# A change to a kernel

A Trainium2 kernel in raw Bass. Each change is traced through the code before it is run; then its result is given, and at the end why.

## The kernel

This version passes the check below. Lines that stand in the diff are not repeated here, as marked.

~~~python
from contextlib import ExitStack
import concourse.bass as bass
from concourse import mybir
ALU = mybir.AluOpType
ACT = mybir.ActivationFunctionType
AX = mybir.AxisListType
# ... lines 7 to 13 stand in the diff
    SCALE = float(D) ** -0.5
    assert DT == 2 and ST == 2 and B % 2 == 0 and B >= 6
    BROW = {n: i for i, n in enumerate(("bp", "bq1", "bk1", "bq2", "bk2", "bv"))}
    x_rows = x.rearrange("b (p t) d -> b p (t d)", t=ST)
    out_rows = out.rearrange("b (p t) d -> b p (t d)", t=ST)
    with ExitStack() as ctx:
        def sb(name, shape, dt=F32):
            return ctx.enter_context(nc.sbuf_tensor(name, shape, dt))
        def ps(name, shape):
            return ctx.enter_context(nc.psum_tensor(name, shape, F32))
        def sem(name):
            return ctx.enter_context(nc.semaphore(name))
        we_in = sb("we_in", [P, DT, D])
        wu_in = sb("wu_in", [P, DT, D])
        wp_in = sb("wp_in", [P, DT, D])
        wq1_in = sb("wq1_in", [P, DT, D])
        wk1_in = sb("wk1_in", [P, DT, D])
# ... lines 31 to 42 stand in the diff
        g2T = sb("g2T", [P, DT, D])
        m_h = sb("m_h", [P, DT, D], F32R)
        m_l = sb("m_l", [P, DT, D], F32R)
        zw_h = sb("zw_h", [P, DT, 2 * D], F32R)
        zw_l = sb("zw_l", [P, DT, 2 * D], F32R)
        condT = sb("condT", [P, DT, B])
        warm = sb("warm", [P, 2])
        biasT = sb("biasT", [P, DT, len(BROW)])
        uT = sb("uT", [P, DT, B])
        rT = sb("rT", [P, DT, B])
        aT = sb("aT", [P, DT, B])
        kappaT = sb("kappaT", [P, DT, B])
        a_kappa = sb("a_kappa", [P, DT, B])
        gT = sb("gT", [P, B, DT])
        q1T = sb("q1T", [P, DT, B])
        q1_k1 = sb("q1_k1", [P, DT, B])
        cT = sb("cT", [P, DT, B])
        rowT = sb("rowT", [P, DT, B])
        w_row = sb("w_row", [B, D])
        row = sb("row", [B, D])
        rows_flat = sb("rows_flat", [33, B, D])
        row_all = sb("row_all", [P, B, D])
        w_all = sb("w_all", [P, B, D])
        a_kappa_col = sb("a_kappa_col", [P, B])
        a1_neg = sb("a1_neg", [P, B])
        a1_diff = sb("a1_diff", [P, B])
        a1_exp = sb("a1_exp", [P, B])
        a1_sum = sb("a1_sum", [P, B])
        a1_rec = sb("a1_rec", [P, B])
        alpha_p1 = sb("alpha_p1", [P, B])
# ... lines 73 to 78 stand in the diff
        t_l = sb("t_l", [P, DT, S], F32R)
        v_h = sb("v_h", [P, ST, D], F32R)
        v_l = sb("v_l", [P, ST, D], F32R)
        x_w = sb("x_w", [P, ST, D])
        shift = sb("shift", [P, 2, ST])
        neg_max = sb("neg_max", [P, ST])
        neg_top = sb("neg_top", [P, ST])
        exp_bias = sb("exp_bias", [P, ST])
        e_nat = sb("e_nat", [P, ST, S])
        den = sb("den", [P, ST])
        r_den = sb("r_den", [P, ST])
        a_nat = sb("a_nat", [P, ST, S])
# ... lines 91 to 125 stand in the diff
        m_ps = t_ps
        def pieces(bank):
            flat = bank[:].rearrange("p t n -> p (t n)")
# ... lines 129 to 137 stand in the diff
            return slice(i, i + 1) if isinstance(i, int) else bass.ds(i, 1)
        def bias_of(name, t):
            return biasT[:, t, BROW[name]:BROW[name] + 1]
        block = ctx.enter_context(nc.Block())
        WARM_UP = 16
        RUNS = [(0, 4), (4, 18), (18, B)]
        @block.sync
# ... lines 145 to 164 stand in the diff
            sp.wait_ge(prep_sb["w_row"], 1)
            sp.dma_start(rows_flat[32:33], w_row[:]).then_inc(w_moved, 16)
            load(2, 0)
            sp.wait_ge(prep_sb["row"], 1)
            sp.dma_start(rows_flat[0:1], row[:]).then_inc(row_moved, 16)
            load(3, 1)
            load(4, 0)
            store(0, 0)
            with sp.Fori(2, B - 4, 2) as i:
                for n in range(2):
                    load(i + (n + 3), (n + 1) % 2)
                    store(i + (n - 1), (n + 1) % 2)
            for i in range(B - 4, B):
                if i + 3 < B:
                    load(i + 3, (i + 1) % 2)
                store(i - 1, (i + 1) % 2)
            for s in range(ST):
                sp.wait_ge(o_done, B + s)
                sp.dma_start(out_rows[B - 1][:, s * D:(s + 1) * D], o_sb[:, 1, s, :]).then_inc(o_stored[1], 16)
            sp.wait_ge(o_stored[0], 16 * (B // 2))
            sp.wait_ge(o_stored[1], 16 * (B // 2 + ST - 1))
        @block.gpsimd
        def _(pool):
            nc.gpsimd.memset(ident[:], 0.0).then_inc(eye_zero, 1)
            pool.wait_ge(eye_zero, 1)
            nc.gpsimd.affine_select(out=ident[:], in_=ident[:], compare_op=ALU.not_equal, fill=1.0,
                                    base=0, pattern=[[-1, P]], channel_multiplier=1).then_inc(eye_made, 1)
            nc.gpsimd.memset(eye[:], 0.0).then_inc(eye_zero, 1)
            pool.wait_ge(eye_zero, 2)
# ... lines 194 to 205 stand in the diff
            def weight_product(dst, lhs, rhs):
                for t in range(DT):
                    for c in range(DT):
                        last = mm(dst[:, t, :], lhs[:, c, t * P:(t + 1) * P], rhs[:, c, :], start=(c == 0), stop=(c == DT - 1))
                return last
            def vector_product(dst, terms):
                for t in range(DT):
                    steps = [(w[:, c, t * P:(t + 1) * P], vT[:, c, :]) for w, vT in terms for c in range(DT)]
                    for n, (w, vT) in enumerate(steps):
                        last = mm(dst[:, t, :], w, vT, start=(n == 0), stop=(n == len(steps) - 1))
                return last
            def feature_sum(dst, products):
# ... lines 218 to 245 stand in the diff
            pe.wait_ge(ld["wq2"], 16)
            weight_product(g1_ps, wq2_in, wT).then_inc(prep_pe["g1"], 1)
            pe.wait_ge(prep_sb["u"], 1)
            pe.wait_ge(ld["wu"], 16)
# ... lines 250 to 257 stand in the diff
            pe.wait_ge(prep_sb["g1"], 1)
            pe.wait_ge(prep_sb["g2"], 1)
            weight_product(m_ps, g1T, g2T).then_inc(prep_pe["m"], 1)
            pe.wait_ge(prep_sb["a_kappa"], 1)
            for c in range(DT):
# ... lines 263 to 268 stand in the diff
                steps = [(l, r, c) for c in range(2) for l, r in ((l_h, r_h), (l_h, r_l), (l_l, r_h))]
                for n, (l, r, c) in enumerate(steps):
                    last = mm(dst, l(c), r(c), start=(first and n == 0), stop=(n == len(steps) - 1), skip_group_check=True)
                return last
            def queries(slot):
                for e in range(DT):
                    c0 = slice(e * P, (e + 1) * P)
                    last = split_product(t_ps[:, e, :], lambda c: m_h[:, c, c0], lambda c: m_l[:, c, c0],
                                         lambda c: x_h[:, slot, c, :], lambda c: x_l[:, slot, c, :])
                last.then_inc(t_done, 1)
            def scores(slot):
                for s in range(ST):
                    c0 = slice(s * P, (s + 1) * P)
                    last = split_product(s_ps[:, s, :], lambda c: t_h[:, c, c0], lambda c: t_l[:, c, c0],
                                         lambda c: x_h[:, slot, c, :], lambda c: x_l[:, slot, c, :])
                last.then_inc(s_done, 1)
            def values(slot, s):
                c0 = slice(s * P, (s + 1) * P)
                return split_product(vo_ps[:, slot, s, :], lambda c: x_h[:, slot, c, c0], lambda c: x_l[:, slot, c, c0],
                                     lambda c: zw_h[:, c, :], lambda c: zw_l[:, c, :])
            def mix(slot):
                for s in range(ST):
                    c0 = slice(s * P, (s + 1) * P)
                    last = split_product(vo_ps[:, slot, s, D:2 * D], lambda c: a_h[:, c, c0], lambda c: a_l[:, c, c0],
                                         lambda c: v_h[:, c, :], lambda c: v_l[:, c, :], first=False)
                last.then_inc(av_done, 1)
            def a_transpose():
                for k in range(ST):
                    for s in range(ST):
                        last = nc.tensor.transpose(at_ps[:, k, s * P:(s + 1) * P], a_nat[:, s, k * P:(k + 1) * P], ident[:])
                last.then_inc(at_done, 1)
            def step(i, slot, but=()):
                other = 1 - slot
                pe.wait_ge(tl_done, i + 1)
                scores(slot)
                if "o" not in but:
# ... lines 305 to 311 stand in the diff
                mix(other)
# ... lines 313 to 327 stand in the diff
            pe.wait_ge(tl_done, 1)
            scores(0)
            pe.wait_ge(prep_sb["w_row"], 1)
            pe.wait_ge(ld["wq1"], 16)
            vector_product(q1_ps, [(wq1_in, condT)])
            pe.wait_ge(ld["wk1"], 16)
            vector_product(k1_ps, [(wk1_in, condT)])
            vector_product(c_ps, [(wv_in[:, 0], condT), (wv_in[:, 1], rT)]).then_inc(prep_pe["heads"], 1)
            for n in ("zh", "zl", "wh", "wl"):
                pe.wait_ge(prep_sb[n], 1)
# ... lines 338 to 344 stand in the diff
            for c in range(DT):
                last = nc.tensor.transpose(row_ps[:, c * P:(c + 1) * P], rowT[:, c, :], ident[:])
            last.then_inc(prep_pe["row"], 1)
# ... lines 348 to 360 stand in the diff
            values(1, 0)
            values(1, 1).then_inc(v_done, 1)
            pe.wait_ge(vl_done, B - 1)
            pe.wait_ge(al_done, B - 1)
            mix(0)
            pe.wait_ge(a_done, B)
            for k in range(ST):
                for s in range(ST):
                    last = nc.tensor.transpose(tail_ps[k][:, s * P:(s + 1) * P], a_nat[:, s, k * P:(k + 1) * P], ident[:])
                last.then_inc(at_done, 1)
            pe.wait_ge(vl_done, B)
            for k in range(ST):
                pe.wait_ge(al_done, B + k)
                for s in range(ST):
                    c0 = slice(s * P, (s + 1) * P)
                    for n, (a, v) in enumerate(((a_h, v_last_h), (a_h, v_last_l), (a_l, v_last_h))):
                        last = mm(vo_ps[:, 1, s, D:2 * D], a[:, k, c0], v[:, k, :], start=False,
                                  stop=(k == ST - 1 and n == 2), skip_group_check=True)
                    if k == ST - 1:
                        last.then_inc(av_done, 1)
# ... lines 381 to 396 stand in the diff
            activation(warm[:, 1:2], ident[:, 0:1], ACT.Exp)
            act.wait_ge(prep_sb["wnat"], 1)
# ... lines 399 to 406 stand in the diff
                    last = activation(t_h[:, e, :], t_ps[:, e, :], ACT.Identity, bias=gT[:, i, e:e + 1])
                last.then_inc(th_done, 1)
            def exponent(i):
                act.wait_ge(bias_done, i + 1)
                for s in range(ST):
                    last = activation(e_nat[:, s, :], s_ps[:, s, :], ACT.Exp, bias=exp_bias[:, s:s + 1],
                                      accum_out=den[:, s:s + 1])
                last.then_inc(e_done, 1)
            def normalise(i):
                act.wait_ge(rden_done, i + 1)
                for s in range(ST):
# ... lines 418 to 433 stand in the diff
            act.wait_ge(prep_sb["sums"], 1)
            activation(a1_exp[:], a1_diff[:], ACT.Exp).then_inc(prep_sb["a1_exp"], 1)
            act.wait_ge(prep_sb["p1_columns"], 1)
            normalise(0)
            t_high(1)
# ... lines 439 to 447 stand in the diff
                normalise(i)
                if "x" not in but:
                    t_high(i + 1)
            step(1, 1)
            with act.Fori(2, B - 2, 2) as i:
                step(i, 0)
                step(i + 1, 1)
            step(B - 2, 0)
            step(B - 1, 1, ("x",))
            act.wait_ge(v_done, B)
            copy(v_last_h, vo_ps[:, 1, :, 0:D]).then_inc(vh_done, 1)
            for k in range(ST):
                act.wait_ge(at_done, B + k)
                copy(a_h[:, k, :], tail_ps[k]).then_inc(ah_done, 1)
        @block.vector
        def _(dve):
# ... lines 464 to 472 stand in the diff
                    last = stt(out=t_l[:, e, :], in0=t_ps[:, e, :], scalar=gT[:, i, e:e + 1],
                               in1=t_h[:, e, :].bitcast(F32), op0=ALU.add, op1=ALU.subtract)
                last.then_inc(tl_done, 1)
            def a_low(i):
                dve.wait_ge(ah_done, i + 1)
                low(a_l[:], at_ps[:], a_h[:]).then_inc(al_done, 1)
            def v_low(i, slot):
                dve.wait_ge(vh_done, i + 1)
                low(v_l[:], vo_ps[:, slot, :, 0:D], v_h[:]).then_inc(vl_done, 1)
            def shifts(i, slot):
                dve.wait_ge(x_loaded[slot], (i - slot) * 8 + 16)
                for s in range(ST):
                    last = stt(out=x_w[:, s, :], in0=x_nat[:, slot, s, :], scalar=1.0, in1=w_all[:, one(i), :].rearrange("p o n -> p (o n)"),
                               op0=ALU.mult, op1=ALU.mult, accum_out=shift[:, slot, s:s + 1])
                last.then_inc(shift_done, 1)
            def maximum(i):
                dve.wait_ge(s_done, i + 1)
                nc.vector.tensor_reduce(neg_max[:], s_ps[:], AX.X, ALU.max, negate=True).then_inc(max_done, 1)
            def exponent_bias(i, slot):
                dve.wait_ge(shift_done, i + 1)
                dve.wait_ge(max_done, i + 1)
                stt(out=neg_top[:], in0=neg_max[:], scalar=a_kappa_col[:, one(i)], in1=shift[:, slot, :],
                    op0=ALU.subtract, op1=ALU.subtract).then_inc(top_done, 1)
                dve.wait_ge(top_done, i + 1)
                stt(out=exp_bias[:], in0=neg_top[:], scalar=a_kappa_col[:, one(i)], in1=shift[:, slot, :],
                    op0=ALU.add, op1=ALU.add).then_inc(bias_done, 1)
            def denominator(i):
                dve.wait_ge(e_done, i + 1)
                nc.vector.reciprocal(r_den[:], den[:]).then_inc(rden_done, 1)
            def output(j, slot, wait=True):
                dve.wait_ge(av_done, j + 1)
                if wait:
                    dve.wait_ge(o_stored[slot], (j - slot) * 8)
# ... lines 506 to 513 stand in the diff
            dve.wait_ge(prep_pe["rT"], 1)
            nc.vector.tensor_copy(rT[:], rT_ps).then_inc(prep_sb["rT"], 1)
# ... lines 516 to 527 stand in the diff
            low(m_l[:], m_ps[:], m_h[:]).then_inc(prep_sb["ml"], 1)
            dve.wait_ge(prep_pe["g"], 1)
# ... lines 530 to 536 stand in the diff
            shifts(0, 0)
            maximum(0)
            dve.wait_ge(prep_sb["g"], 1)
            exponent_bias(0, 0)
            dve.wait_ge(prep_pe["heads"], 1)
            for t in range(DT):
                last = ts(q1T[:, t, :], q1_ps[:, t, :], bias_of("bq1", t), None, ALU.add)
            last.then_inc(prep_sb["q1"], 1)
            for t in range(DT):
                ts(cT[:, t, :], c_ps[:, t, :], bias_of("bv", t), None, ALU.add)
            dve.wait_ge(prep_sb["q1"], 1)
            for t in range(DT):
                last = stt(out=q1_k1[:, t, :], in0=k1_ps[:, t, :], scalar=bias_of("bk1", t), in1=q1T[:, t, :],
                           op0=ALU.add, op1=ALU.mult)
            last.then_inc(prep_sb["heads"], 1)
            denominator(0)
            dve.wait_ge(prep_pe["sums"], 1)
            ts(a1_neg[:], a1_ps, -SCALE, None, ALU.mult).then_inc(prep_sb["a1_neg"], 1)
            dve.wait_ge(prep_sb["a1_neg"], 1)
            stt(out=a1_diff[:], in0=a1_ps, scalar=SCALE, in1=a1_neg[:], op0=ALU.mult, op1=ALU.add)\
                .then_inc(prep_sb["sums"], 1)
            dve.wait_ge(prep_sb["a1_exp"], 1)
            ts(a1_sum[:], a1_exp[:], float(S), None, ALU.mult).then_inc(prep_sb["a1_sum"], 1)
            dve.wait_ge(prep_sb["a1_sum"], 1)
            nc.vector.reciprocal(a1_rec[:], a1_sum[:]).then_inc(prep_sb["a1_rec"], 1)
            dve.wait_ge(prep_sb["a1_rec"], 1)
            dve.wait_ge(ld["alpha"], 16)
            stt(out=alpha_p1[:], in0=a1_exp[:], scalar=alpha_in[:], in1=a1_rec[:], op0=ALU.mult, op1=ALU.mult)\
                .then_inc(prep_sb["alpha_p1"], 1)
            dve.wait_ge(prep_sb["alpha_p1"], 1)
            ts(neg_alpha_p1[:], alpha_p1[:], -1.0, None, ALU.mult)
            ts(a_row_sum[:], alpha_p1[:], -float(S), 1.0, ALU.mult, ALU.add).then_inc(prep_sb["p1_columns"], 1)
            dve.wait_ge(prep_sb["p1_columns"], 1)
            for t in range(DT):
                last = tt(cT[:, t, :], cT[:, t, :], a_row_sum[:], ALU.mult)
            last.then_inc(prep_sb["c_scaled"], 1)
            dve.wait_ge(prep_sb["c_scaled"], 1)
            tt(rowT[:], cT[:], rT[:], ALU.add).then_inc(prep_sb["rowT"], 1)
            dve.wait_ge(prep_pe["row"], 1)
            nc.vector.tensor_copy(row[:], row_ps).then_inc(prep_sb["row"], 1)
            t_low(1)
# ... lines 578 to 585 stand in the diff
                denominator(i)
                if "x" not in but:
                    shifts(i + 1, 1 - slot)
                if "row" in but:
                    dve.wait_ge(row_spread, 1)
                output(i - 1, 1 - slot, "first" not in but)
                if "x" not in but:
                    t_low(i + 1)
            step(1, 1, ("first", "row"))
            step(2, 0, ("first",))
            dve.wait_ge(w_spread, len(RUNS))
            step(3, 1)
            dve.wait_ge(row_spread, len(RUNS))
            with dve.Fori(4, B - 2, 2) as i:
                step(i, 0)
                step(i + 1, 1)
            step(B - 2, 0)
            step(B - 1, 1, ("x",))
            dve.wait_ge(vh_done, B)
            low(v_last_l, vo_ps[:, 1, :, 0:D], v_last_h).then_inc(vl_done, 1)
            for k in range(ST):
                dve.wait_ge(ah_done, B + k)
                low(a_l[:, k, :], tail_ps[k], a_h[:, k, :]).then_inc(al_done, 1)
            dve.wait_ge(o_stored[1], (B - 2) * 8)
# ... lines 610 to 618 stand in the diff
    from concourse import mybir as _mybir
    from concourse.bass_utils import run_bass_kernel_spmd as _run
# ... lines 621 to 627 stand in the diff
        args.append(nc.dram_tensor(f"in_{name}", a.shape, _mybir.dt.from_np(a.dtype), kind="ExternalInput").ap())
    out = nc.dram_tensor("out_0", arrays["in_x"].shape, _mybir.dt.float32, kind="ExternalOutput").ap()
    build(nc, *args, out)
    r = _run(nc, [arrays], core_ids=[0])
    return r.results[0]["out_0"]
~~~

## The check

Each version is built for the chip and then run in the instruction-level simulator with its race detector on. The run must end, and the outputs must be finite and agree with the reference within bounds. A version can fail by a data race, a semaphore race, a deadlock, NaN or inf, wrong values, a read of memory that it has not written, or a refusal by the build. The simulator fills memory that was never written with NaN and refuses most reads of bytes that still belong to an earlier tile.

## Change 1, to the kernel above

~~~diff
--- before.py
+++ after.py
@@ -7,7 +7,7 @@
 F32 = mybir.dt.float32
 F32R = mybir.dt.float32r
 P = 128
-def build(nc, x, cond, Wul, Wp, Wq1, Wq2, Wk1, Wk2, Wv, alpha, biases, out):
+def build(nc, x, Wul, Wp, Wq1, Wq2, Wk1, Wk2, Wv, alpha, x_columns, we_columns, cond_columns, bias_columns, out):
     B, S, D = x.shape
     DT = D // P
     ST = S // P
@@ -31,12 +31,12 @@
         wq2_in = sb("wq2_in", [P, DT, D])
         wk2_in = sb("wk2_in", [P, DT, D])
         wv_in = sb("wv_in", [P, 2, DT, D])
-        cond_in = sb("cond_in", [B, D])
-        bias_in = sb("bias_in", [len(BROW), D])
+        weT_in = sb("weT_in", [P, DT, D])
         alpha_in = sb("alpha_in", [P, 1])
         ident = sb("ident", [P, P])
         eye = sb("eye", [P, DT, D])
         ones = sb("ones", [P, P])
+        zeros = sb("zeros", [P, DT, S])
         wT = sb("wT", [P, DT, D])
         w_nat = sb("w_nat", [P, DT, D])
         g1T = sb("g1T", [P, DT, D])
@@ -73,6 +73,7 @@
         neg_alpha_p1 = sb("neg_alpha_p1", [P, B])
         a_row_sum = sb("a_row_sum", [P, B])
         x_nat = sb("x_nat", [P, 2, ST, D])
+        x_col = sb("x_col", [P, 2, DT, S])
         x_h = sb("x_h", [P, 2, DT, S], F32R)
         x_l = sb("x_l", [P, 2, DT, S], F32R)
         t_h = sb("t_h", [P, DT, S], F32R)
@@ -91,35 +92,37 @@
         a_h = sb("a_h", [P, ST, S], F32R)
         a_l = sb("a_l", [P, ST, S], F32R)
         o_sb = sb("o_sb", [P, 2, ST, D])
-        xt_ps = ps("xt_ps", [P, DT, S])
         t_ps = ps("t_ps", [P, DT, S])
         s_ps = ps("s_ps", [P, ST, S])
         at_ps = ps("at_ps", [P, ST, S])
+        at_last_ps = ps("at_last_ps", [P, 2 * S])
         vo_ps = ps("vo_ps", [P, 2, ST, 2 * D])
-        tail_ps = (at_ps[:, 0, :], xt_ps[:, 0, :])
+        tail_ps = (at_ps[:, 0, :], at_last_ps[:, 0:S])
         v_last_h, v_last_l = x_h[:, 0], x_l[:, 0]
-        ld = {n: sem("ld_" + n) for n in ("we", "wu", "wp", "wq1", "wk1", "wq2", "wk2", "wv", "cond", "bias", "alpha")}
+        ld = {n: sem("ld_" + n) for n in ("we", "weT", "wu", "wp", "wq1", "wk1", "wq2", "wk2", "wv", "cond", "bias", "alpha")}
         x_loaded = [sem("x_loaded0"), sem("x_loaded1")]
+        xc_loaded = [sem("xc_loaded0"), sem("xc_loaded1")]
         eye_zero = sem("eye_zero")
         eye_made = sem("eye_made")
         ones_made = sem("ones_made")
-        prep_pe = {n: sem("pe_" + n) for n in ("cond", "wT", "u", "rT", "g1", "g2", "a_kappa", "m", "z", "g", "w_row",
+        zeros_made = sem("zeros_made")
+        prep_pe = {n: sem("pe_" + n) for n in ("u", "rT", "g1", "g2", "a_kappa", "m", "z", "g", "w_row",
                                                "heads", "sums", "row")}
-        prep_sb = {n: sem("sb_" + n) for n in ("cond", "wT", "wnat", "u", "rT", "g1", "g2", "a_kappa", "products", "mh", "ml",
+        prep_sb = {n: sem("sb_" + n) for n in ("wT", "wnat", "u", "rT", "g1", "g2", "a_kappa", "products", "mh", "ml",
                                                "zh", "zl", "wh", "wl", "g", "w_row", "q1", "heads", "a1_neg", "sums", "a1_exp",
                                                "a1_sum", "a1_rec", "alpha_p1", "p1_columns", "c_scaled", "rowT", "row")}
         w_moved = sem("w_moved")
         row_moved = sem("row_moved")
         w_spread = sem("w_spread")
         row_spread = sem("row_spread")
-        xt_done, t_done, s_done, v_done, at_done, av_done = (sem(n) for n in ("xt_done", "t_done", "s_done", "v_done", "at_done", "av_done"))
-        xh_done, th_done, e_done, a_done, vh_done, ah_done = (
-            sem(n) for n in ("xh_done", "th_done", "e_done", "a_done", "vh_done", "ah_done"))
-        xl_done, tl_done, shift_done, max_done, top_done, bias_done, rden_done, vl_done, al_done, o_done = (
-            sem(n) for n in ("xl_done", "tl_done", "shift_done", "max_done", "top_done", "bias_done", "rden_done",
+        xh_done, xs_done = sem("xh_done"), sem("xs_done")
+        t_done, s_done, v_done, at_done, av_done = (sem(n) for n in ("t_done", "s_done", "v_done", "at_done", "av_done"))
+        th_done, e_done, a_done, vh_done, ah_done = (
+            sem(n) for n in ("th_done", "e_done", "a_done", "vh_done", "ah_done"))
+        tl_done, shift_done, max_done, top_done, bias_done, rden_done, vl_done, al_done, o_done = (
+            sem(n) for n in ("tl_done", "shift_done", "max_done", "top_done", "bias_done", "rden_done",
                              "vl_done", "al_done", "o_done"))
         o_stored = [sem("o_stored0"), sem("o_stored1")]
-        wT_ps = vo_ps[:, 0, 0, :].rearrange("p (t n) -> p t n", t=DT)
         g1_ps = vo_ps[:, 0, 1, :].rearrange("p (t n) -> p t n", t=DT)
         g2_ps = vo_ps[:, 1, 0, :].rearrange("p (t n) -> p t n", t=DT)
         z_ps = vo_ps[:, 1, 1, :].rearrange("p (t n) -> p t n", t=DT)
@@ -129,9 +132,8 @@
             return [flat[:, n:n + DT * B].rearrange("p (t b) -> p t b", t=DT) for n in range(0, flat.shape[1], DT * B)]
         u_ps, rT_ps, a_ps, kappa_ps, g_ps = pieces(s_ps)[:5]
         a_kappa_ps = pieces(s_ps)[5][:, 0, :]
-        condT_ps, q1_ps, k1_ps, c_ps = pieces(at_ps)[:4]
-        a1_ps = pieces(at_ps)[4][:, 0, :]
-        biasT_ps = pieces(at_ps)[5][:, :, 0:len(BROW)]
+        q1_ps, k1_ps, c_ps = pieces(at_ps)[:3]
+        a1_ps = pieces(at_ps)[3][:, 0, :]
         w_ps = at_ps[0:B, 0, :]
         row_ps = at_ps[0:B, 0, :]
         def one(i):
@@ -145,20 +147,26 @@
         def _(sp):
             def weight(dst, src, name):
                 sp.dma_start(dst, src.rearrange("(t p) n -> p t n", p=P)).then_inc(ld[name], 16)
-            weight(we_in[:], Wul[D:2 * D, :], "we")
-            weight(wp_in[:], Wp, "wp")
+            def load_x(j, slot):
+                sp.dma_start(x_nat[:, slot].rearrange("p t d -> p (t d)"), x_rows[j]).then_inc(x_loaded[slot], 16)
+            def load_xc(j, slot):
+                sp.dma_start(x_col[:, slot], x_columns[j]).then_inc(xc_loaded[slot], 16)
+            sp.dma_start(weT_in[:], we_columns).then_inc(ld["weT"], 16)
             weight(wq2_in[:], Wq2, "wq2")
             weight(wk2_in[:], Wk2, "wk2")
-            weight(wu_in[:], Wul[0:D, :], "wu")
-            for b in range(2):
-                sp.dma_start(x_nat[:, b].rearrange("p t d -> p (t d)"), x_rows[b]).then_inc(x_loaded[b], 16)
+            load_xc(0, 0)
+            weight(we_in[:], Wul[D:2 * D, :], "we")
             sp.dma_start(wv_in[:].rearrange("p h t n -> p (h t) n"), Wv.rearrange("(a p) n -> p a n", p=P)).then_inc(ld["wv"], 16)
+            load_x(0, 0)
+            load_xc(1, 1)
+            load_x(1, 1)
             weight(wq1_in[:], Wq1, "wq1")
             weight(wk1_in[:], Wk1, "wk1")
             def load(j, slot):
-                sp.wait_ge(xt_done, j - 1)
+                sp.wait_ge(xs_done, j - 1)
+                load_xc(j, slot)
                 sp.wait_ge(shift_done, j - 1)
-                sp.dma_start(x_nat[:, slot].rearrange("p t d -> p (t d)"), x_rows[j]).then_inc(x_loaded[slot], 16)
+                load_x(j, slot)
             def store(j, slot):
                 sp.wait_ge(o_done, j + 1)
                 sp.dma_start(out_rows[j], o_sb[:, slot].rearrange("p t d -> p (t d)")).then_inc(o_stored[slot], 16)
@@ -194,12 +202,33 @@
             nc.gpsimd.affine_select(out=eye[:], in_=eye[:], compare_op=ALU.not_equal, fill=1.0,
                                     base=0, pattern=[[P, DT], [-1, D]], channel_multiplier=1).then_inc(eye_made, 1)
             nc.gpsimd.memset(ones[:], 1.0).then_inc(ones_made, 1)
+            def split(j, slot, wait=True):
+                pool.wait_ge(xc_loaded[slot], (j - slot) * 8 + 16)
+                if wait:
+                    pool.wait_ge(v_done, j - 1)
+                nc.gpsimd.tensor_tensor(x_h[:, slot], x_col[:, slot], zeros[:], ALU.add).then_inc(xh_done, 1)
+                pool.wait_ge(xh_done, j + 1)
+                nc.gpsimd.tensor_tensor(x_l[:, slot], x_col[:, slot], x_h[:, slot].bitcast(F32), ALU.subtract).then_inc(xs_done, 1)
+            def spread(partition, dst, run, done, splits):
+                b0, b1 = RUNS[run]
+                pool.wait_ge(xs_done, splits)
+                nc.gpsimd.partition_broadcast(dst[:, b0:b1, :], rows_flat[partition:partition + 1, b0:b1, :]).then_inc(done, 1)
+                pool.wait_ge(done, run + 1)
+            nc.gpsimd.memset(zeros[:], 0.0).then_inc(zeros_made, 1)
+            pool.wait_ge(zeros_made, 1)
+            split(0, 0, False)
+            split(1, 1, False)
             pool.wait_ge(w_moved, 16)
-            for b0, b1 in RUNS:
-                nc.gpsimd.partition_broadcast(w_all[:, b0:b1, :], rows_flat[32:33, b0:b1, :]).then_inc(w_spread, 1)
+            for run in range(len(RUNS)):
+                spread(32, w_all, run, w_spread, 2)
+            split(2, 0)
             pool.wait_ge(row_moved, 16)
-            for b0, b1 in RUNS:
-                nc.gpsimd.partition_broadcast(row_all[:, b0:b1, :], rows_flat[0:1, b0:b1, :]).then_inc(row_spread, 1)
+            for run in range(len(RUNS)):
+                spread(0, row_all, run, row_spread, 3 + run)
+                split(3 + run, (3 + run) % 2)
+            with pool.Fori(6, B, 2) as j:
+                split(j, 0)
+                split(j + 1, 1)
         @block.tensor
         def _(pe):
             mm = nc.tensor.matmul
@@ -218,28 +247,10 @@
                 for c in range(DT):
                     last = mm(dst, ones[:], products[:, c, :], start=(c == 0), stop=(c == DT - 1))
                 return last
-            def x_transpose(j, slot):
-                for d in range(DT):
-                    for s in range(ST):
-                        last = nc.tensor.transpose(xt_ps[:, d, s * P:(s + 1) * P], x_nat[:, slot, s, d * P:(d + 1) * P], ident[:])
-                last.then_inc(xt_done, 1)
             pe.wait_ge(eye_made, 1)
             for n in range(WARM_UP):
                 nc.tensor.transpose(vo_ps[:, 1, 1, 0:P], ident[:], ident[:])
             pe.wait_ge(ld["cond"], 16)
-            for c in range(DT):
-                nc.tensor.transpose(condT_ps[:, c, :], cond_in[:, c * P:(c + 1) * P], ident[0:B, 0:B])
-            pe.wait_ge(ld["bias"], 16)
-            for c in range(DT):
-                last = nc.tensor.transpose(biasT_ps[:, c, :], bias_in[:, c * P:(c + 1) * P], ident[0:len(BROW), 0:len(BROW)])
-            last.then_inc(prep_pe["cond"], 1)
-            pe.wait_ge(ld["we"], 16)
-            for c in range(DT):
-                for e in range(DT):
-                    last = nc.tensor.transpose(wT_ps[:, c, e * P:(e + 1) * P], we_in[:, e, c * P:(c + 1) * P], ident[:])
-            last.then_inc(prep_pe["wT"], 1)
-            pe.wait_ge(ones_made, 1)
-            pe.wait_ge(prep_sb["cond"], 1)
             pe.wait_ge(ld["wp"], 16)
             vector_product(u_ps, [(wp_in, condT)]).then_inc(prep_pe["u"], 1)
             pe.wait_ge(prep_sb["wT"], 1)
@@ -250,8 +261,6 @@
             vector_product(rT_ps, [(wu_in, uT)]).then_inc(prep_pe["rT"], 1)
             pe.wait_ge(ld["wk2"], 16)
             weight_product(g2_ps, wk2_in, wT).then_inc(prep_pe["g2"], 1)
-            pe.wait_ge(x_loaded[0], 16)
-            x_transpose(0, 0)
             pe.wait_ge(prep_sb["rT"], 1)
             vector_product(a_ps, [(wq2_in, rT)])
             vector_product(kappa_ps, [(wk2_in, rT)]).then_inc(prep_pe["a_kappa"], 1)
@@ -263,6 +272,7 @@
                 last = mm(w_ps, kappaT[:, c, :], g1T[:, c, :], start=(c == 0), stop=(c == DT - 1))
             last.then_inc(prep_pe["w_row"], 1)
             vector_product(g_ps, [(g2T, aT)])
+            pe.wait_ge(ones_made, 1)
             pe.wait_ge(prep_sb["products"], 1)
             feature_sum(a_kappa_ps, a_kappa).then_inc(prep_pe["g"], 1)
             def split_product(dst, l_h, l_l, r_h, r_l, first=True):
@@ -305,7 +315,7 @@
                     pe.wait_ge(o_done, i - 1)
                 values(slot, 0)
                 if "t" not in but:
-                    pe.wait_ge(xl_done, i + 2)
+                    pe.wait_ge(xs_done, i + 2)
                     queries(other)
                 pe.wait_ge(vl_done, i)
                 pe.wait_ge(al_done, i)
@@ -313,15 +323,10 @@
                 values(slot, 1).then_inc(v_done, 1)
                 pe.wait_ge(a_done, i + 1)
                 a_transpose()
-                if "xt" not in but:
-                    pe.wait_ge(x_loaded[slot], (i - slot) * 8 + 32)
-                    x_transpose(i + 2, slot)
             pe.wait_ge(prep_sb["mh"], 1)
             pe.wait_ge(prep_sb["ml"], 1)
-            pe.wait_ge(xl_done, 1)
+            pe.wait_ge(xs_done, 1)
             queries(0)
-            pe.wait_ge(x_loaded[1], 16)
-            x_transpose(1, 1)
             pe.wait_ge(ld["wv"], 16)
             weight_product(z_ps, wT, wv_in[:, 1]).then_inc(prep_pe["z"], 1)
             pe.wait_ge(prep_sb["g"], 1)
@@ -338,7 +343,7 @@
             values(0, 0)
             pe.wait_ge(prep_sb["heads"], 1)
             feature_sum(a1_ps, q1_k1).then_inc(prep_pe["sums"], 1)
-            pe.wait_ge(xl_done, 2)
+            pe.wait_ge(xs_done, 2)
             queries(1)
             values(0, 1).then_inc(v_done, 1)
             pe.wait_ge(prep_sb["rowT"], 1)
@@ -348,13 +353,11 @@
             pe.wait_ge(prep_sb["row"], 1)
             pe.wait_ge(a_done, 1)
             a_transpose()
-            pe.wait_ge(x_loaded[0], 32)
-            x_transpose(2, 0)
             step(1, 1, ("o",))
             with pe.Fori(2, B - 2, 2) as i:
                 step(i, 0)
                 step(i + 1, 1)
-            step(B - 2, 0, ("xt",))
+            step(B - 2, 0)
             pe.wait_ge(tl_done, B)
             scores(1)
             pe.wait_ge(o_done, B - 2)
@@ -381,16 +384,15 @@
         @block.scalar
         def _(act):
             copy, activation = nc.scalar.copy, nc.scalar.activation
-            act.dma_start(cond_in[:], cond).then_inc(ld["cond"], 16)
-            act.dma_start(bias_in[:], biases).then_inc(ld["bias"], 16)
+            act.dma_start(condT[:], cond_columns).then_inc(ld["cond"], 16)
+            act.dma_start(biasT[:], bias_columns).then_inc(ld["bias"], 16)
+            act.dma_start(wp_in[:], Wp.rearrange("(t p) n -> p t n", p=P)).then_inc(ld["wp"], 16)
+            act.dma_start(wu_in[:], Wul[0:D, :].rearrange("(t p) n -> p t n", p=P)).then_inc(ld["wu"], 16)
             act.dma_start(alpha_in[:], alpha.rearrange("(a n) -> a n", a=1).to_broadcast([P, 1])).then_inc(ld["alpha"], 16)
             act.wait_ge(eye_made, 1)
             activation(warm[:, 0:1], ident[:, 0:1], ACT.Gelu)
-            act.wait_ge(prep_pe["cond"], 1)
-            copy(biasT[:], biasT_ps)
-            copy(condT[:], condT_ps).then_inc(prep_sb["cond"], 1)
             act.wait_ge(prep_pe["u"], 1)
-            act.wait_ge(prep_sb["cond"], 1)
+            act.wait_ge(ld["bias"], 16)
             for t in range(DT):
                 last = activation(uT[:, t, :], u_ps[:, t, :], ACT.Gelu, bias=bias_of("bp", t))
             last.then_inc(prep_sb["u"], 1)
@@ -399,8 +401,6 @@
             copy(zw_h[:, :, D:2 * D], w_nat[:]).then_inc(prep_sb["wh"], 1)
             act.wait_ge(prep_pe["g2"], 1)
             copy(g2T[:], g2_ps).then_inc(prep_sb["g2"], 1)
-            def x_high(slot):
-                copy(x_h[:, slot], xt_ps[:]).then_inc(xh_done, 1)
             def t_high(i):
                 act.wait_ge(t_done, i + 1)
                 for e in range(DT):
@@ -418,16 +418,12 @@
                     last = activation(a_nat[:, s, :], e_nat[:, s, :], ACT.Identity, bias=neg_alpha_p1[:, one(i)],
                                       scale=r_den[:, s:s + 1])
                 last.then_inc(a_done, 1)
-            act.wait_ge(xt_done, 1)
-            x_high(0)
             act.wait_ge(prep_pe["m"], 1)
             copy(m_h[:], m_ps[:]).then_inc(prep_sb["mh"], 1)
             act.wait_ge(prep_pe["w_row"], 1)
             copy(w_row[:], w_ps).then_inc(prep_sb["w_row"], 1)
             act.wait_ge(prep_sb["g"], 1)
             t_high(0)
-            act.wait_ge(xt_done, 2)
-            x_high(1)
             act.wait_ge(prep_pe["z"], 1)
             copy(zw_h[:, :, 0:D], z_ps).then_inc(prep_sb["zh"], 1)
             exponent(0)
@@ -439,9 +435,6 @@
             def step(i, slot, but=()):
                 act.wait_ge(at_done, i)
                 copy(a_h[:], at_ps[:]).then_inc(ah_done, 1)
-                if "x" not in but:
-                    act.wait_ge(xt_done, i + 2)
-                    x_high(1 - slot)
                 act.wait_ge(v_done, i)
                 copy(v_h[:], vo_ps[:, 1 - slot, :, 0:D]).then_inc(vh_done, 1)
                 exponent(i)
@@ -464,9 +457,6 @@
             tt, ts, stt = nc.vector.tensor_tensor, nc.vector.tensor_scalar, nc.vector.scalar_tensor_tensor
             def low(dst, src, high):
                 return tt(dst, src, high.bitcast(F32), ALU.subtract)
-            def x_low(i, slot):
-                dve.wait_ge(xh_done, i + 1)
-                low(x_l[:, slot], xt_ps[:], x_h[:, slot]).then_inc(xl_done, 1)
             def t_low(i):
                 dve.wait_ge(th_done, i + 1)
                 for e in range(DT):
@@ -506,8 +496,9 @@
                 tt(o_sb[:, slot], vo_ps[:, slot, :, D:2 * D], row_all[:, one(j), :].to_broadcast([P, ST, D]),
                    ALU.add).then_inc(o_done, 1)
             dve.wait_ge(eye_made, 2)
-            dve.wait_ge(prep_pe["wT"], 1)
-            tt(wT[:], wT_ps, eye[:], ALU.add).then_inc(prep_sb["wT"], 1)
+            dve.wait_ge(ld["weT"], 16)
+            tt(wT[:], weT_in[:], eye[:], ALU.add).then_inc(prep_sb["wT"], 1)
+            dve.wait_ge(ld["we"], 16)
             tt(w_nat[:], we_in[:], eye[:], ALU.add).then_inc(prep_sb["wnat"], 1)
             dve.wait_ge(prep_pe["g1"], 1)
             ts(g1T[:], g1_ps, SCALE, None, ALU.mult).then_inc(prep_sb["g1"], 1)
@@ -516,12 +507,11 @@
             dve.wait_ge(prep_sb["wh"], 1)
             low(zw_l[:, :, D:2 * D], w_nat[:], zw_h[:, :, D:2 * D]).then_inc(prep_sb["wl"], 1)
             dve.wait_ge(prep_pe["a_kappa"], 1)
-            dve.wait_ge(prep_sb["cond"], 1)
+            dve.wait_ge(ld["bias"], 16)
             for t in range(DT):
                 ts(aT[:, t, :], a_ps[:, t, :], bias_of("bq2", t), SCALE, ALU.add, ALU.mult)
                 last = ts(kappaT[:, t, :], kappa_ps[:, t, :], bias_of("bk2", t), None, ALU.add)
             last.then_inc(prep_sb["a_kappa"], 1)
-            x_low(0, 0)
             dve.wait_ge(prep_sb["a_kappa"], 1)
             tt(a_kappa[:], aT[:], kappaT[:], ALU.mult).then_inc(prep_sb["products"], 1)
             dve.wait_ge(prep_sb["mh"], 1)
@@ -530,7 +520,6 @@
             nc.vector.tensor_copy(a_kappa_col[:], a_kappa_ps)
             nc.vector.tensor_copy(gT[:].rearrange("p b t -> p t b"), g_ps).then_inc(prep_sb["g"], 1)
             t_low(0)
-            x_low(1, 1)
             dve.wait_ge(prep_sb["zh"], 1)
             low(zw_l[:, :, 0:D], z_ps, zw_h[:, :, 0:D]).then_inc(prep_sb["zl"], 1)
             dve.wait_ge(w_spread, 1)
@@ -578,8 +567,6 @@
             shifts(1, 1)
             def step(i, slot, but=()):
                 a_low(i - 1)
-                if "x" not in but:
-                    x_low(i + 1, 1 - slot)
                 maximum(i)
                 exponent_bias(i, slot)
                 v_low(i - 1, 1 - slot)
@@ -610,9 +597,11 @@
             for s in range(ST):
                 dve.wait_ge(av_done, B + s)
                 tt(o_sb[:, 1, s, :], vo_ps[:, 1, s, D:2 * D], row_all[:, B - 1, :], ALU.add).then_inc(o_done, 1)
-_INS = ["x", "cond_1024", "L0_cond_weight_matrix", "L0_cond_W_proj", "L1_cond_Wq1", "L1_cond_Wq2", "L1_cond_Wk1",
-        "L1_cond_Wk2", "L1_cond_Wv", "L1_cond_alpha"]
+_INS = ["x", "L0_cond_weight_matrix", "L0_cond_W_proj", "L1_cond_Wq1", "L1_cond_Wq2", "L1_cond_Wk1", "L1_cond_Wk2",
+        "L1_cond_Wv", "L1_cond_alpha"]
 _BIASES = ["L0_cond_b_proj", "L1_cond_bq1", "L1_cond_bk1", "L1_cond_bq2", "L1_cond_bk2", "L1_cond_bv"]
+def _columns(a):
+    return a.T.reshape(a.shape[1] // P, P, a.shape[0]).transpose(1, 0, 2)
 def kernel(**inputs):
     import numpy as _np
     import concourse.bacc as _bacc
@@ -621,7 +610,12 @@
     nc = _bacc.Bacc("TRN2", target_bir_lowering=False, num_devices=1)
     arrays, args = {}, []
     laid_out = {name: inputs[name] for name in _INS}
-    laid_out["biases"] = _np.stack([_np.asarray(inputs[name]) for name in _BIASES])
+    x = _np.asarray(inputs["x"])
+    b, s, d = x.shape
+    laid_out["x_columns"] = x.reshape(b, P, s // P, d // P, P).transpose(0, 4, 3, 2, 1).reshape(b, P, d // P, s)
+    laid_out["we_columns"] = _columns(_np.asarray(inputs["L0_cond_weight_matrix"])[d:])
+    laid_out["cond_columns"] = _columns(_np.asarray(inputs["cond_1024"]))
+    laid_out["bias_columns"] = _columns(_np.stack([_np.asarray(inputs[name]) for name in _BIASES]))
     for name, a in laid_out.items():
         a = _np.ascontiguousarray(a)
         arrays[f"in_{name}"] = a
~~~

### Trace

1. Hunks in order.
- `build` arguments: `cond` and `biases` go; `x_columns`, `we_columns`, `cond_columns` and `bias_columns` come.
- SBUF: `cond_in` and `bias_in` go; `weT_in`, `zeros` and `x_col` come.
- PSUM: `xt_ps` goes, `at_last_ps` comes, and `tail_ps[1]` moves to it.
- Semaphores: `xt_done`, `xl_done` and the `cond`/`wT` handshakes go; `xs_done`, `xc_loaded`, `zeros_made` and `ld["weT"]` come. The `at_ps` pieces are renumbered.
- sync: `load_x`/`load_xc`, a new initial order, and a gate on `xs_done`.
- gpsimd: `split`, `spread`, and a loop from 6 to B.
- tensor: transposes removed, `xl_done` becomes `xs_done`, and the `ones_made` wait moves.
- scalar and vector: `x_high` and `x_low` removed; `condT` and `biasT` come by DMA; `wT` comes from `weT_in`.
- host: layouts.

2. Space. DT = ST = 2 and P = 128 give D = S = 256. PSUM: `t_ps`, `s_ps`, `at_ps` and `at_last_ps` take 2 KiB each and `vo_ps` 2·2·512·4 = 8 KiB, so 16 KiB in all, which is the eight banks the Trainium skill gives in its PSUM page. SBUF grows by 2 + 2 + 4 KiB less two 1 KiB rows, about 6 KiB, which is small.

3. Are the host layouts those the transposes made? The old one gave `xt[dp, d, t*128+p] = x[2p+t, d*128+dp]`. The new reshape has axes (b, p, t, dc, dp), and `transpose(0, 4, 3, 2, 1)` gives (b, dp, dc, t, p), flattened to t*128+p: equal. `_columns` gives `[p, c, row] = a[row, c*128+p]`. The old `wT[cp, c, e*128+ep] = We[e*128+ep, c*128+cp]`: equal, and likewise for cond and biases. The order of `_INS` followed by the four layouts matches `build`'s signature.

4. Who writes the moved reads? `condT` is written by a DMA on `ld["cond"]`, and PE waits 16 before `u_ps`. `biasT` is on `ld["bias"]`; ACT waits before the Gelu, DVE before `aT`, and all later `bias_of` reads on DVE follow. `weT_in` and `we_in` each have a wait before `wT` and `w_nat`, and `eye_made` 2 comes first. `wp` and `wu` keep their names and PE waits. `ones_made` still precedes the first `feature_sum`. No remaining line uses a deleted name.

5. Pool `split`, first trips. `zeros` is waited for by `zeros_made`. j=0: `xc_loaded[0]` ≥ 16; the add writes `x_h[:, 0]`, then `pool.wait_ge(xh_done, 1)`, then the subtract increments `xs_done` to 1. That wait also covers the skill's GpSimd warning that consecutive Pool instructions are no barrier. j=1: `xc_loaded[1]` ≥ 16. j=2: (2-0)*8+16 = 32; j=3: 32; j=4 and 5: 48; j=6: 64. Both operands are SBUF, shapes [128,2,256] each, and the outputs are the same F32R buffers as before. Elementwise add and subtract are work GpSimd does, with no PSUM operand. The result equals the old high/low split provided the F32R output rounds on this engine as on ACT; no printed line denies it.

6. Does Pool overwrite `x_h` while PE still reads? Split j replaces j-2 and waits `v_done` ≥ j-1. Step i=j-2 issues `values(slot, 1).then_inc(v_done, 1)` as its last use of that slot, after `scores`, `values(slot, 0)`, and `queries(slot)` one step earlier. The value is then j-1. j=2: `values(0, 1)` gives 1. j=B-1: `v_done` B-2, from step B-3. The gate is exact.

7. `x_col` and `x_nat` reuse. `load(j)` waits `xs_done` ≥ j-1, meaning split j-2 ended, and that split's subtract followed the completed add. `x_nat` has only `shifts` as reader now, guarded by `shift_done` ≥ j-1. Two DMAs on one semaphore: `load_xc(2)` goes out only after `xs_done` 1, which followed the wait for 16, so the increments never mix; slot 1 likewise through `xs_done` 2.

8. Can the queue orders deadlock? Pool: splits 0 and 1 need only initial loads, then `w_moved`. That needs `w_row`, which PE makes before `queries(0)`. `spread(32, ...)` runs with `xs_done` 2. Split 2 needs `load(2, 0)`, whose `load_xc` needs only `xs_done` 1 after the `w_row` DMA, and `v_done` 1. `v_done` 1 needs `xs_done` 2: present.
Then `row_moved`: SP first finishes `load(2, 0)`, whose `shift_done` 1 needs `w_spread` 1: given. The row chain on PE and DVE needs no third split.

9. Middle trips. `spread` run 0 waits `xs_done` 3, true after split 2. Split 3 needs `load(3, 1)` (`xs_done` 2, `shift_done` 2 from `shifts(1, 1)`) and `v_done` 2; PE step 1 needs `xs_done` 3 and `o_done` not at all. Split 4 needs `shift_done` 3 only through later SP order; DVE step 1 supplies it before its `row_spread` 1 wait. `v_done` 3 comes from step 2, which needs `xs_done` 4 and `o_done` 1; run 0 of the rows suffices. DVE's wait for `row_spread` 3 follows step 3, whose `t_low(4)` needs split 4; the third `spread` follows split 4 on Pool and waits for nothing from DVE. Split 5 needs `load(5, 1)`: `xs_done` 4 and `shift_done` 4 (DVE step 2), after `store(0, 0)` with `o_done` 1. No cycle.

10. Last trips. SP's loop ends with loads B-3 and B-2; the tail loads B-1. Pool's loop ends at j=B-2 with splits B-2 and B-1, so `xs_done` reaches B. PE `step(B-2, 0)` waits `xs_done` B for `queries(1)`. `v_last_h` in `x_h[:, 0]` is written after `v_done` B, past every reader and past split B-2.

11. Could the renumbered `at_ps` pieces collide? With B=32, `q1`, `k1`, `c`, `a1` take columns 0, 64, 128, 192, and `row_ps` and `w_ps` cover 0 to 255. `a1_ps` now lies under `row_ps`. `q1_ps` is written after `prep_sb["w_row"]`, so ACT has read `w_ps`. `a1_ps` is written after `prep_sb["heads"]`. `row_ps` is written after `prep_sb["rowT"]`, downstream of `sums`, where DVE finished `a1_ps`. Matmul groups there are sequential and closed, so `first_mm` clearing hurts none.

12. Did removed ACT and DVE blocks carry ordering? `t_ps` reuse holds by `tl_done`, `s_ps` by the exponent-before-`t_high` order on ACT, `at_ps` by `al_done`, and `vo_ps` by `vl_done` and `o_done`. None leaned on `xh_done` or `xl_done`. `at_last_ps` has one writer, the tail transpose, read behind `at_done`.

13. Forecast: no fault was met. The riskiest access is Pool's rewrite of `x_h[:, slot]` under PE, closed by `pool.wait_ge(v_done, j - 1)`. A residual doubt is the F32R output of GpSimd. A pass is expected.

Verdict before the run: it passes the check (chance of passing: 86 in 100).

### Result

The version passed the check.

## Why change 1 passed

A near version failed with a data race:

~~~text
RaceCondition: Serialization hazard (Pool instruction with Q7 core 2 reading SBUF partitions 32-47 then Pool instruction with Q7 core 0 reading SBUF partitions 32-47): the earlier instruction is Pool instruction #15 and engine Pool is only synchronized with Pool instructions through #14 when the current instruction issues; two Q7 cores both reading, or both writing, the same 16 SBUF partitions at the same time can corrupt data and hang the Pool engine (seen on trn2 hardware). Make the Pool engine wait for the earlier instruction's completion before it issues the current one.
Earlier instruction:
[cut]
~~~

From that version to this one:

~~~diff
--- before.py
+++ after.py
@@ -210,7 +210,9 @@
                 pool.wait_ge(xh_done, j + 1)
                 nc.gpsimd.tensor_tensor(x_l[:, slot], x_col[:, slot], x_h[:, slot].bitcast(F32), ALU.subtract).then_inc(xs_done, 1)
-            def spread(partition, dst, run, done):
+            def spread(partition, dst, run, done, splits):
                 b0, b1 = RUNS[run]
+                pool.wait_ge(xs_done, splits)
                 nc.gpsimd.partition_broadcast(dst[:, b0:b1, :], rows_flat[partition:partition + 1, b0:b1, :]).then_inc(done, 1)
+                pool.wait_ge(done, run + 1)
             nc.gpsimd.memset(zeros[:], 0.0).then_inc(zeros_made, 1)
             pool.wait_ge(zeros_made, 1)
@@ -219,13 +221,10 @@
             pool.wait_ge(w_moved, 16)
             for run in range(len(RUNS)):
-                spread(32, w_all, run, w_spread)
+                spread(32, w_all, run, w_spread, 2)
             split(2, 0)
             pool.wait_ge(row_moved, 16)
-            spread(0, row_all, 0, row_spread)
-            split(3, 1)
-            spread(0, row_all, 1, row_spread)
-            split(4, 0)
-            spread(0, row_all, 2, row_spread)
-            split(5, 1)
+            for run in range(len(RUNS)):
+                spread(0, row_all, run, row_spread, 3 + run)
+                split(3 + run, (3 + run) % 2)
             with pool.Fori(6, B, 2) as j:
                 split(j, 0)
~~~

The change could most easily have broken where `partition_broadcast` now shares the Pool queue with the `split` adds and subtracts. The broadcast reads from `rows_flat[32:33]` or `rows_flat[0:1]`, while a split works on all 128 partitions. The message states the rule: two Q7 cores both reading, or both writing, the same 16 partitions at once can corrupt data and hang the engine, and Pool must wait for the earlier instruction's completion first.

Two lines keep that. `pool.wait_ge(xs_done, splits)` makes a broadcast wait for the last subtract: 2 before the `w_all` runs, then 3, 4 and 5 before the `row_all` runs. `pool.wait_ge(done, run + 1)` makes whatever follows wait for the broadcast.

The near version lacks both lines. Its message names an earlier read of partitions 32-47 by core 2 and a later one by core 0. Likely the earlier is the subtract of `split(1, 1, False)` and the later the first `w_all` broadcast from partition 32; the instructions themselves are cut. `w_moved` does not order that pair, since no wait that leads to the DMA of `w_row` is on `xs_done`.

Before the change the broadcasts stood only among themselves after `w_moved` and `row_moved`, with no splits on the queue.

The trace in hindsight. The forecast was right, but no step decided it on the real risk. Step 5 used the core warning only for `pool.wait_ge(xh_done, 1)` inside a split. Step 8 read "`spread(32, ...)` runs with `xs_done` 2" as a deadlock matter, and the wait on `done` was never examined. Step 13 took the riskiest access to be the rewrite of `x_h`, which `v_done` does guard.

Step 2's "about 6 KiB" holds: `x_col` is 2·2·256·4 = 4 KiB, `zeros` 2 and `weT_in` 2, and less two rows of 1 KiB that is 6. Step 9 asks too much of the loads of splits 3 and 5: `load` issues `load_xc` before its wait on `shift_done`, so `shift_done` 2 and 4 are not conditions of the `load_xc` that those splits wait for. That error does no harm to the step's finding of no cycle.

Step 11's "With B=32" is a guess, as B is not printed. The pass settles the doubt about the F32R output on GpSimd for the simulator only; chip not run.

To carry over. When Pool compute over all partitions is put on the same queue as a `partition_broadcast`, check for a completion wait both before and after each broadcast, since it can read partitions with a different core from the one the neighbour uses, as the broadcast from partition 32 does.
